# Three-slot rounded ring, four-unit user-term buffers, and a new order of matmuls per tile in the last group

A Trainium2 kernel in raw Bass, reviewed for correctness before it was run.

## The reference

~~~python
import numpy as np
import jax
import jax.numpy as jnp
def _softmax(x, axis=-1):
    return jax.nn.softmax(x, axis=axis)
def _gelu(x):
    return jax.nn.gelu(x, approximate=True)
def _silu(x):
    return jax.nn.silu(x)
def _sigmoid(x):
    return jax.nn.sigmoid(x)
def _layernorm(x, axis=-1, eps=1e-05):
    m = jnp.mean(x, axis=axis, keepdims=True)
    v = jnp.var(x, axis=axis, keepdims=True)
    return (x - m) / jnp.sqrt(v + eps)
def _scatter_add(tgt, idx, src, axis=0):
    return tgt.at[idx].add(src)
def _segment_sum(src, seg, n):
    return jax.ops.segment_sum(src, seg, n)
kernel_name = 'mk_adj_preln_d1_adj_r2_bb32ed'
def setup_inputs(seed: int=0):
    np.random.seed(seed)
    _w = jnp.asarray
    def _rec_inputs():
        import jax
        import jax.numpy as jnp
        _gk = jax.random.key(seed)
        x = -8.776e-05 + 1 * jax.random.normal(jax.random.fold_in(_gk, 1), (10000, 128), jnp.float32)
        _a = jax.random.bernoulli(jax.random.fold_in(_gk, 2), 0.0016, (10000, 10000))
        _a = jnp.logical_or(_a, jnp.eye(10000, dtype=bool))
        _af = _a.astype(jnp.float32)
        _af = _af * jax.random.uniform(jax.random.fold_in(_gk, 3), (10000, 10000), jnp.float32, 0.05, 1)
        adj = _af
        return (x, adj)
    x, adj = _rec_inputs()
    def _L0_gnn_setup():
        import jax, jax.numpy as jnp
        import numpy as np
        N_USER = 10000
        N_ITEM = 10000
        HID = 128
        key = jax.random.key(seed)
        k1, k2, k3, k4, k5, k6, k7 = jax.random.split(key, 7)
        scale = 1.0 / np.sqrt(HID)
        return {'user_feat': jax.random.normal(k1, (N_USER, HID), dtype=jnp.float32), 'item_feat': jax.random.normal(k2, (N_ITEM, HID), dtype=jnp.float32), 'adj': jax.random.uniform(k3, (N_USER, N_ITEM), dtype=jnp.float32), 'W_item': jax.random.uniform(k4, (HID, HID), dtype=jnp.float32, minval=-scale, maxval=scale), 'b_item': jax.random.uniform(k5, (HID,), dtype=jnp.float32, minval=-scale, maxval=scale), 'W_user': jax.random.uniform(k6, (HID, HID), dtype=jnp.float32, minval=-scale, maxval=scale), 'b_user': jax.random.uniform(k7, (HID,), dtype=jnp.float32, minval=-scale, maxval=scale)}
    _L0_gnn_all = _L0_gnn_setup()
    _L0_gnn_in = {k: v for k, v in _L0_gnn_all.items() if k in ('item_feat', 'W_item', 'b_item', 'W_user', 'b_user')}
    del _L0_gnn_all
    return {'x': x, 'adj': adj, 'L0_gnn_item_feat': _L0_gnn_in['item_feat'], 'L0_gnn_W_item': _L0_gnn_in['W_item'], 'L0_gnn_b_item': _L0_gnn_in['b_item'], 'L0_gnn_W_user': _L0_gnn_in['W_user'], 'L0_gnn_b_user': _L0_gnn_in['b_user']}
def reference(x, adj, L0_gnn_item_feat, L0_gnn_W_item, L0_gnn_b_item, L0_gnn_W_user, L0_gnn_b_user):
    import jax
    import jax.numpy as jnp
    def _L0_gnn_ref(user_feat, item_feat, adj, W_item, b_item, W_user, b_user):
        import jax, jax.numpy as jnp
        import numpy as np
        N_USER = 10000
        N_ITEM = 10000
        HID = 128
        h = item_feat @ W_item.T + b_item
        b = user_feat @ W_user.T + b_user
        return jax.nn.relu(adj @ h + b)
    h = jnp.maximum(_layernorm(x, axis=-1), 0.0)
    x = x + _L0_gnn_ref(h, L0_gnn_item_feat, adj, L0_gnn_W_item, L0_gnn_b_item, L0_gnn_W_user, L0_gnn_b_user)
    return x
_drawn_inputs = setup_inputs
def setup_inputs(seed=0):
    import zlib
    import numpy as np
    out = dict(_drawn_inputs(seed))
    spreads = {}
    factors = {}
    for name, (base, spread) in spreads.items():
        noise = np.random.default_rng([zlib.crc32(name.encode()), seed]).standard_normal(out[name].shape)
        drawn = base * np.exp(spread * noise) if base else spread * noise
        out[name] = jnp.asarray(drawn.astype(out[name].dtype))
    for name, factor in factors.items():
        out[name] = (out[name] * factor).astype(out[name].dtype)
    return out
~~~

## The kernel before

This version passed the check below.

~~~python
from contextlib import ExitStack
import concourse.bass as bass
from concourse import mybir
P = 128
N_USER = 10000
N_ITEM = 10000
HID = 128
EPS = 1e-5
ACC_BANKS = 4
BANK_PITCH = 512
SLOT_W = ACC_BANKS * BANK_PITCH
BANK_W = 512
GROUP_W = ACC_BANKS * BANK_W
GROUPS = -(-N_USER // GROUP_W)
LAST_BANK_W = N_USER - (GROUPS * ACC_BANKS - 1) * BANK_W
BLOCK = 32
SLICES = HID // BLOCK
UNIT_BLOCKS = BANK_W // BLOCK
GROUP_BLOCKS = GROUP_W // BLOCK
WARM_BLOCKS = P // BLOCK
RING_GAP = 96
CHUNKS = N_ITEM // P
REM = N_ITEM - CHUNKS * P
A_SLOTS = 8
S_SLOTS = 4
PAIR = 2
ROWS_BLOCK = 64
REM_ROWS = 3 * REM + 2
REM_HI = 2 * REM
DMA_SCRATCH = 8192
REM_AFTER = 30
TRIO = 3
TRIOS = CHUNKS // TRIO
TRIO_W = TRIO * P
H_BANKS = 2
LEAD = 2
ITEM_SLOTS = 2
PIECE_TRIOS = 2
PIECES = TRIOS // PIECE_TRIOS
PIECE_W = PIECE_TRIOS * TRIO_W
PIECE_TILES = PIECE_TRIOS * TRIO
UNITS = ACC_BANKS
BODY = 12
H_REM_AT = 28
BU_AT = 24
WU_AT = 38
FREE = 1
QUARTERED = 2
HALVED = 10
ROWS_AT = 14
SMALL_AFTER = 18
PARTS = ACC_BANKS - 1
GATHERS = 2 * SLICES - 1
WARM_FIRST = 7
WARM_THEN = 4
LAST_TILES = 3
assert 0 < LAST_BANK_W <= BANK_W <= BANK_PITCH and BANK_W % BLOCK == 0 and SLICES * BLOCK == P
assert CHUNKS % TRIO == 0 and PIECES * PIECE_TRIOS == TRIOS
assert REM_ROWS <= ROWS_BLOCK and PAIR * ROWS_BLOCK <= P and ACC_BANKS % PAIR == 0
F32 = mybir.dt.float32
F32R = mybir.dt.float32r
ALU = mybir.AluOpType
ACT = mybir.ActivationFunctionType
AX_X = mybir.AxisListType.X
SUM_EVERY = 2
REM_EVERY = 4
FIRST = {"sum": 22, "mean": 33, "centre": 34, "square": 37, "sum_squares": 38, "wide_every": 4, "eps": 55, "sqrt": 57, "root": 58,
         "norm": (59, 63, 67, 72), "turned": (61, 65, 70, 74), "turned_lo": (62, 66, 71, 75), "user": (66, 77),
         "rem_round": 48, "rem_subtract": 50, "rem": 56}
LATER = {"sum": 6, "mean": 18, "centre": 19, "square": 22, "sum_squares": 23, "wide_every": 5, "eps": 44, "sqrt": 46, "root": 47,
         "norm": (52, 57, 62, 68), "turned": (55, 60, 66, 71), "turned_lo": (56, 61, 67, 72), "user": (62, 74),
         "rem_round": 32, "rem_subtract": 35, "rem": 46}
X_AT = 14
AHEAD = 2
def unit_at(c, at, every):
    k, rest = divmod(c - at, every)
    return k if rest == 0 and 0 <= k < UNITS else None
def unit_in(c, tiles):
    return tiles.index(c) if c in tiles else None
def at_of(g, step):
    return (FIRST if g == 0 else LATER)[step]
def bank_w(g, k):
    return LAST_BANK_W if g == GROUPS - 1 and k == ACC_BANKS - 1 else BANK_W
def blocks(g, k):
    return slice(k * UNIT_BLOCKS, k * UNIT_BLOCKS + -(-bank_w(g, k) // BLOCK))
def parts_of(g, c):
    if g > 0 or c >= QUARTERED + HALVED:
        return 1
    return ACC_BANKS if c < QUARTERED else ACC_BANKS // 2
def parts_before(c):
    return sum(parts_of(0, i) - 1 for i in range(c))
def group_w(g):
    return sum(bank_w(g, k) for k in range(ACC_BANKS))
def graph_layer(nc, adj_tiles, adj_rem, item_t, x_slices, x_t, w_item_and_bias, w_user_t, b_user, out_t):
    with ExitStack() as ctx:
        def sb(name, shape, dt=F32):
            return ctx.enter_context(nc.sbuf_tensor(name, shape, dt))
        def sem(name):
            return ctx.enter_context(nc.semaphore(name))
        wi_bi = sb("wi_bi", [P, 2, HID])
        wi, bi = wi_bi[:, 0, :], wi_bi[:, 1, :]
        wu_at = nc.sbuf_base
        wu = sb("wu", [P, HID])
        wu_lo = nc.alloc_sbuf_tensor_at("wu_lo", [P, HID], F32R, offset=wu_at)
        wu_hi = sb("wu_hi", [P, HID], F32R)
        sb("gap", [P, RING_GAP])
        hi_ring = sb("hi_ring", [P, S_SLOTS, SLOT_W], F32R)
        h_hi = sb("h_hi", [P, CHUNKS, HID], F32R)
        h_lo = sb("h_lo", [P, CHUNKS, HID], F32R)
        ring_at = nc.sbuf_base
        a_ring = sb("a_ring", [P, A_SLOTS, SLOT_W])
        lo_ring = nc.alloc_sbuf_tensor_at("lo_ring", [P, A_SLOTS, SLOT_W], F32R, offset=ring_at)
        rem_at = nc.sbuf_base
        a_rem = sb("a_rem", [P, PAIR, BANK_W])
        rem_parts = sb("rem_parts", [P, PAIR, BANK_W], F32R)
        turned_hi = nc.alloc_sbuf_tensor_at("turned_hi", [P, PAIR, BANK_W], F32R, offset=rem_at)
        turned_lo = nc.alloc_sbuf_tensor_at("turned_lo", [P, PAIR, BANK_W], F32R, offset=rem_at + PAIR * BANK_W * 4)
        h_rem = sb("h_rem", [P, HID], F32R)
        bu = sb("bu", [1, HID])
        bu_hi = sb("bu_hi", [1, HID], F32R)
        bu_lo = sb("bu_lo", [1, HID], F32R)
        items = sb("items", [P, ITEM_SLOTS, PIECE_W])
        items_rem = sb("items_rem", [P, REM])
        h_full = sb("h_full", [P, H_BANKS, TRIO, HID])
        h_full_rem_at = nc.sbuf_base
        h_full_rem = sb("h_full_rem", [REM, HID])
        h_rem_lo = nc.alloc_sbuf_tensor_at("h_rem_lo", [REM, HID], F32R, offset=h_full_rem_at)
        y_at = nc.sbuf_base
        y = sb("y", [P, ACC_BANKS, BANK_W])
        gathered = nc.alloc_sbuf_tensor_at("gathered", [P, SLICES, GROUP_BLOCKS], F32, offset=y_at + PARTS * BANK_W * 4)
        rows = sb("rows", [P, GROUP_BLOCKS, BLOCK])
        normed_t = sb("normed_t", [P, UNIT_BLOCKS, BLOCK])
        squares = normed_t
        stat = sb("stat", [P, 5, GROUP_BLOCKS])
        sums, var, std, inv, root = (stat[:, i, :] for i in range(5))
        banks = [[ctx.enter_context(nc.psum_tensor(f"acc{half}{k}", [P, 512], F32)) for k in range(ACC_BANKS)] for half in range(2)]
        h_banks, h_rem_bank, warm_bank = banks[1][2:4], banks[1][1], banks[1][0]
        def acc_of(g):
            return banks[g % 2]
        def columns_of(blocks_tile):
            return blocks_tile[:, :, :].rearrange("p b i -> p (b i)")
        w_item_loaded = sem("w_item_loaded")
        user_loaded = sem("user_loaded")
        item_loaded = [sem(f"item_loaded{i}") for i in range(ITEM_SLOTS)]
        item_first_loaded = sem("item_first_loaded")
        item_rem_loaded = sem("item_rem_loaded")
        a_loaded = [sem(f"a_loaded{s}") for s in range(A_SLOTS)]
        part_hi = sem("part_hi")
        part_lo = sem("part_lo")
        rem_loaded = sem("rem_loaded")
        rem_moved = sem("rem_moved")
        rem_hi_set = sem("rem_hi_set")
        rem_lo_set = sem("rem_lo_set")
        h_rem_lo_set = sem("h_rem_lo_set")
        bu_hi_set = sem("bu_hi_set")
        bu_lo_set = sem("bu_lo_set")
        wu_hi_set = sem("wu_hi_set")
        wu_lo_set = sem("wu_lo_set")
        turned_hi_set = sem("turned_hi_set")
        turned_lo_set = sem("turned_lo_set")
        rows_loaded = [sem(f"rows_loaded{k}") for k in range(UNITS)]
        warm_set = sem("warm_set")
        sums_gathered = sem("sums_gathered")
        squares_gathered = sem("squares_gathered")
        h_first_done = sem("h_first_done")
        h_first_summed = sem("h_first_summed")
        h_first_hi_set = sem("h_first_hi_set")
        h_first_lo_set = sem("h_first_lo_set")
        h_done = sem("h_done")
        h_summed = sem("h_summed")
        h_hi_set = sem("h_hi_set")
        h_lo_set = sem("h_lo_set")
        h_rem_done = sem("h_rem_done")
        h_rem_summed = sem("h_rem_summed")
        rem_set = sem("rem_set")
        hi_written = sem("hi_written")
        lo_written = sem("lo_written")
        hi_used = [sem(f"hi_used{s}") for s in range(S_SLOTS)]
        chunk_used = [sem(f"chunk_used{s}") for s in range(S_SLOTS)]
        acc_done = sem("acc_done")
        y_ready = [sem(f"y_ready{k}") for k in range(ACC_BANKS)]
        stored = sem("stored")
        last_stored = sem("last_stored")
        rem_used = sem("rem_used")
        chain = sem("chain")
        summed = sem("summed")
        mean_ready = sem("mean_ready")
        centred_ready = sem("centred_ready")
        squares_ready = sem("squares_ready")
        squares_summed = sem("squares_summed")
        var_summed = sem("var_summed")
        var_ready = sem("var_ready")
        std_ready = sem("std_ready")
        root_ready = sem("root_ready")
        normed_ready = sem("normed_ready")
        normed_t_ready = sem("normed_t_ready")
        user_done = sem("user_done")
        x_loaded = sem("x_loaded")
        block = ctx.enter_context(nc.Block())
        @block.sync
        def _(sp):
            def load_piece(piece):
                slot = piece % ITEM_SLOTS
                if piece >= ITEM_SLOTS:
                    sp.wait_ge(h_done, PIECE_TRIOS * (piece - ITEM_SLOTS + 1))
                sp.dma_start(items[:, slot, :], item_t[:, piece * PIECE_W:(piece + 1) * PIECE_W]).then_inc(item_loaded[slot], 16)
            def load_tile(g, c):
                n = g * CHUNKS + c
                s, old = n % A_SLOTS, n - A_SLOTS
                if old >= 0:
                    sp.wait_ge(chunk_used[old % S_SLOTS], old // S_SLOTS + 1)
                sp.dma_start(a_ring[:, s, 0:group_w(g)], adj_tiles[n, :, 0:group_w(g)]).then_inc(a_loaded[s], 16)
            def load_rem(g):
                if g > 0:
                    sp.wait_ge(user_done, UNITS * g)
                for k in range(ACC_BANKS):
                    row, n = k % PAIR * ROWS_BLOCK, BANK_W
                    sp.dma_start(a_rem[row:row + REM_ROWS, k // PAIR, 0:n], adj_rem[g * ACC_BANKS + k, :, 0:n]).then_inc(rem_loaded, 16)
            def load_small():
                sp.dma_start(items_rem[:, :], item_t[:, CHUNKS * P:N_ITEM]).then_inc(item_rem_loaded, 16)
                sp.dma_start(wu[:, :], w_user_t).then_inc(user_loaded, 16)
                sp.dma_start(bu[:, :], b_user).then_inc(user_loaded, 16)
            def store(k):
                sp.wait_ge(y_ready[k], GROUPS)
                sp.dma_start(out_t[GROUPS - 1, :, k, 0:BANK_W], y[:, k, 0:BANK_W]).then_inc(last_stored, 16)
            sp.dma_start(items[:, 0, 0:TRIO_W], item_t[:, 0:TRIO_W]).then_inc(item_first_loaded, 16)
            load_tile(0, 0)
            sp.dma_start(items[:, 0, TRIO_W:PIECE_W], item_t[:, TRIO_W:PIECE_W]).then_inc(item_loaded[0], 16)
            load_tile(0, 1)
            load_tile(0, 2)
            load_piece(1)
            for c in range(3, A_SLOTS):
                if c == PIECE_TILES:
                    load_piece(2)
                load_tile(0, c)
            for g in range(GROUPS):
                for c in range(CHUNKS):
                    if g == 0 and c == SMALL_AFTER:
                        load_small()
                    if c == REM_AFTER:
                        load_rem(g)
                    if g == 0 and c % PIECE_TILES == 0 and 2 <= c // PIECE_TILES < PIECES - 1:
                        load_piece(c // PIECE_TILES + 1)
                    if g > 0 or c >= A_SLOTS:
                        load_tile(g, c)
            for k in range(PARTS):
                store(k)
            sp.wait_ge(last_stored, 16 * ACC_BANKS)
        @block.gpsimd
        def _(pool):
            nc.gpsimd.memset(normed_t[:, 0:WARM_BLOCKS, :], 1.0).then_inc(warm_set, 1)
            def load_rows(g, k):
                pool.dma_start(rows[:, blocks(g, k), :], x_slices[g, :, blocks(g, k), :]).then_inc(rows_loaded[k], 16)
            def load_x(g, k):
                pool.dma_start(y[:, k, 0:bank_w(g, k)], x_t[g, :, k, 0:bank_w(g, k)]).then_inc(x_loaded, 16)
            def gather(arrived):
                pool.dma_start(gathered[:, 0, :], sums[:, :]).then_inc(arrived, 16)
                for turn in range(1, SLICES):
                    at = turn * BLOCK
                    pool.dma_start(gathered[0:P - at, turn, :], sums[at:P, :]).then_inc(arrived, 16)
                    pool.dma_start(gathered[P - at:P, turn, :], sums[0:at, :]).then_inc(arrived, 16)
            def gather_sums(g):
                pool.wait_ge(summed, UNITS * (g + 1))
                gather(sums_gathered)
            def gather_squares(g):
                pool.wait_ge(mean_ready, g + 1)
                pool.wait_ge(squares_summed, UNITS * (g + 1))
                gather(squares_gathered)
            def move_rem_weights():
                pool.wait_ge(h_rem_lo_set, 1)
                pool.wait_ge(bu_hi_set, 1)
                pool.wait_ge(bu_lo_set, 1)
                for part in range(PAIR):
                    row = part * ROWS_BLOCK
                    pool.dma_start(h_rem[row + REM:row + 2 * REM, :], h_rem_lo[:, :]).then_inc(rem_moved, 16)
                    pool.dma_start(h_rem[row + 3 * REM:row + 3 * REM + 1, :], bu_hi[:, :]).then_inc(rem_moved, 16)
                    pool.dma_start(h_rem[row + 3 * REM + 1:row + 3 * REM + 2, :], bu_lo[:, :]).then_inc(rem_moved, 16)
            for g in range(GROUPS):
                if g > 0:
                    for k in range(ACC_BANKS):
                        pool.wait_ge(y_ready[k], g)
                        pool.dma_start(out_t[g - 1, :, k, :], y[:, k, :]).then_inc(stored, 16)
                    pool.wait_ge(stored, g * (16 * ACC_BANKS))
                if g == 0:
                    for k in range(UNITS):
                        pool.wait_ge(hi_written, ROWS_AT + SUM_EVERY * k)
                        load_rows(0, k)
                for k in range(UNITS):
                    if k == (1 if g == 0 else 0):
                        gather_sums(g)
                    if k == PARTS:
                        gather_squares(g)
                        pool.wait_ge(var_summed, g + 1)
                    pool.wait_ge(hi_written, g * CHUNKS + X_AT + k * BODY)
                    load_x(g, k)
                    if (g, k) == (0, 1):
                        move_rem_weights()
                if g + 1 < GROUPS:
                    for k in range(UNITS):
                        pool.wait_ge(normed_t_ready, g * UNITS + k + 1)
                        load_rows(g + 1, k)
        @block.scalar
        def _(act):
            act.dma_start(wi_bi[:, :, :], w_item_and_bias).then_inc(w_item_loaded, 16)
            def tile_there(g, c):
                n = g * CHUNKS + c
                act.wait_ge(a_loaded[n % A_SLOTS], (n // A_SLOTS + 1) * 16)
            def slot_free(g, c):
                n = g * CHUNKS + c
                if n >= S_SLOTS:
                    act.wait_ge(lo_written, n - S_SLOTS + 1)
                    act.wait_ge(hi_used[n % S_SLOTS], n // S_SLOTS)
            def round_hi(g, c):
                n, cols = g * CHUNKS + c, slice(0, group_w(g))
                tile_there(g, c)
                slot_free(g, c)
                nc.scalar.copy(hi_ring[:, n % S_SLOTS, cols], a_ring[:, n % A_SLOTS, cols]).then_inc(hi_written, 1)
            def round_part(c, part, parts):
                s, r, w = c % A_SLOTS, c % S_SLOTS, GROUP_W // parts
                if part == 0:
                    tile_there(0, c)
                    slot_free(0, c)
                cols = slice(part * w, (part + 1) * w)
                nc.scalar.copy(hi_ring[:, r, cols], a_ring[:, s, cols]).then_inc(part_hi if part < parts - 1 else hi_written, 1)
            def h_first_round_hi():
                act.wait_ge(h_first_summed, 1)
                nc.scalar.copy(h_hi[:, 0, :], h_full[:, 0, 0, :]).then_inc(h_first_hi_set, 1)
            def h_round_hi(trio):
                if trio == 0:
                    act.wait_ge(h_summed, 1)
                    nc.scalar.copy(h_hi[:, 1:TRIO, :], h_full[:, 0, 1:TRIO, :]).then_inc(h_hi_set, 1)
                    return
                act.wait_ge(h_summed, trio + 1)
                nc.scalar.copy(h_hi[:, trio * TRIO:(trio + 1) * TRIO, :], h_full[:, trio % H_BANKS, :, :]).then_inc(h_hi_set, 1)
            def h_rem_round():
                act.wait_ge(h_rem_summed, 1)
                for part in range(PAIR):
                    for at in (0, REM_HI):
                        row = part * ROWS_BLOCK + at
                        nc.scalar.copy(h_rem[row:row + REM, :], h_full_rem[:, :]).then_inc(rem_set, 1)
            def bu_round():
                act.wait_ge(user_loaded, 2 * 16)
                nc.scalar.copy(bu_hi[:, :], bu[:, :]).then_inc(bu_hi_set, 1)
            def wu_round():
                nc.scalar.copy(wu_hi[:, :], wu[:, :]).then_inc(wu_hi_set, 1)
            def left_over_round(g, part):
                if part == 0:
                    act.wait_ge(rem_loaded, (g + 1) * (16 * ACC_BANKS))
                    if g > 0:
                        act.wait_ge(rem_used, g)
                rows_p = slice(part * ROWS_BLOCK, part * ROWS_BLOCK + REM_ROWS)
                nc.scalar.copy(rem_parts[rows_p, :, :], a_rem[rows_p, :, :]).then_inc(rem_hi_set, 1)
            def turned_round(g, k):
                u, n = g * UNITS + k, bank_w(g, k)
                act.wait_ge(normed_t_ready, u + 1)
                if k < PAIR:
                    act.wait_ge(rem_used, g + 1)
                else:
                    act.wait_ge(user_done, u - PAIR + 1)
                nc.scalar.copy(turned_hi[:, k % PAIR, 0:n], columns_of(normed_t)[:, 0:n]).then_inc(turned_hi_set, 1)
            def square(g, k):
                u, b = g * UNITS + k, blocks(g, k)
                n = b.stop - b.start
                act.wait_ge(centred_ready, u + 1)
                if k > 0:
                    act.wait_ge(squares_summed, u)
                elif g > 0:
                    act.wait_ge(turned_lo_set, u)
                nc.scalar.activation(squares[:, 0:n, :], rows[:, b, :], ACT.Square).then_inc(squares_ready, 1)
            def root_of_var(g):
                act.wait_ge(var_ready, g + 1)
                nc.scalar.activation(std, var, ACT.Sqrt).then_inc(std_ready, 1)
            for g in range(GROUPS):
                for c in range(CHUNKS):
                    parts = parts_of(g, c)
                    if parts > 1:
                        for part in range(parts):
                            if c == 0 and part == 0:
                                h_first_round_hi()
                            if c == 0 and part == 2:
                                h_round_hi(0)
                            round_part(c, part, parts)
                    else:
                        round_hi(g, c)
                    if g == 0 and c in (1, 4):
                        h_round_hi(1 if c == 1 else 2)
                    if g == 0 and c % TRIO == 0 and c >= 2 * TRIO and c // TRIO + 1 < TRIOS:
                        h_round_hi(c // TRIO + 1)
                    if g == 0 and c == BU_AT:
                        bu_round()
                    if g == 0 and c == H_REM_AT + 4:
                        h_rem_round()
                    if g == 0 and c == WU_AT:
                        wu_round()
                    if c - at_of(g, "rem_round") in (0, REM_EVERY):
                        left_over_round(g, (c - at_of(g, "rem_round")) // REM_EVERY)
                    k = unit_at(c, at_of(g, "square"), at_of(g, "wide_every"))
                    if k is not None:
                        square(g, k)
                    if c == at_of(g, "sqrt"):
                        root_of_var(g)
                    k = unit_in(c, at_of(g, "turned"))
                    if k is not None:
                        turned_round(g, k)
            act.wait_ge(y_ready[PARTS], GROUPS)
            act.dma_start(out_t[GROUPS - 1, :, PARTS, 0:LAST_BANK_W], y[:, PARTS, 0:LAST_BANK_W]).then_inc(last_stored, 16)
        @block.vector
        def _(dve):
            def subtract_lo(g, c):
                n, cols = g * CHUNKS + c, slice(0, group_w(g))
                s, r = n % A_SLOTS, n % S_SLOTS
                dve.wait_ge(hi_written, n + 1)
                nc.vector.tensor_tensor(lo_ring[:, s, cols], a_ring[:, s, cols], hi_ring[:, r, cols], ALU.subtract).then_inc(lo_written, 1)
            def subtract_part(c, part, parts):
                s, r, w = c % A_SLOTS, c % S_SLOTS, GROUP_W // parts
                if part < parts - 1:
                    dve.wait_ge(part_hi, parts_before(c) + part + 1)
                else:
                    dve.wait_ge(hi_written, c + 1)
                cols = slice(part * w, (part + 1) * w)
                nc.vector.tensor_tensor(lo_ring[:, s, cols], a_ring[:, s, cols], hi_ring[:, r, cols],
                                        ALU.subtract).then_inc(part_lo if part < parts - 1 else lo_written, 1)
            def h_first_add_bias():
                dve.wait_ge(h_first_done, 1)
                nc.vector.tensor_tensor(h_full[:, 0, 0, :], h_rem_bank[:, 0:HID], bi, ALU.add).then_inc(h_first_summed, 1)
            def h_first_subtract_lo():
                dve.wait_ge(h_first_hi_set, 1)
                nc.vector.tensor_tensor(h_lo[:, 0, :], h_full[:, 0, 0, :], h_hi[:, 0, :], ALU.subtract).then_inc(h_first_lo_set, 1)
            def h_add_bias(trio):
                dve.wait_ge(h_done, trio + 1)
                if trio >= H_BANKS:
                    dve.wait_ge(h_lo_set, trio - H_BANKS + 1)
                if trio == 0:
                    nc.vector.tensor_tensor(h_full[:, 0, 1:TRIO, :], h_banks[0][:, HID:TRIO_W].rearrange("p (c d) -> p c d", d=HID),
                                            bi.unsqueeze(1).broadcast_to([P, TRIO - 1, HID]), ALU.add).then_inc(h_summed, 1)
                    return
                nc.vector.tensor_tensor(h_full[:, trio % H_BANKS, :, :],
                                        h_banks[trio % H_BANKS][:, 0:TRIO_W].rearrange("p (c d) -> p c d", d=HID),
                                        bi.unsqueeze(1).broadcast_to([P, TRIO, HID]), ALU.add).then_inc(h_summed, 1)
            def h_subtract_lo(trio):
                dve.wait_ge(h_hi_set, trio + 1)
                if trio == 0:
                    nc.vector.tensor_tensor(h_lo[:, 1:TRIO, :], h_full[:, 0, 1:TRIO, :], h_hi[:, 1:TRIO, :],
                                            ALU.subtract).then_inc(h_lo_set, 1)
                    return
                nc.vector.tensor_tensor(h_lo[:, trio * TRIO:(trio + 1) * TRIO, :], h_full[:, trio % H_BANKS, :, :],
                                        h_hi[:, trio * TRIO:(trio + 1) * TRIO, :], ALU.subtract).then_inc(h_lo_set, 1)
            def h_rem_add_bias():
                dve.wait_ge(h_rem_done, 1)
                nc.vector.tensor_tensor(h_full_rem[:, :], h_rem_bank[0:REM, 0:HID], bi[0:REM, :], ALU.add).then_inc(h_rem_summed, 1)
            def h_rem_subtract_lo():
                dve.wait_ge(rem_set, 2 * PAIR)
                nc.vector.tensor_tensor(h_rem_lo[:, :], h_full_rem[:, :], h_rem[0:REM, :], ALU.subtract).then_inc(h_rem_lo_set, 1)
            def bu_subtract_lo():
                dve.wait_ge(bu_hi_set, 1)
                nc.vector.tensor_tensor(bu_lo[:, :], bu[:, :], bu_hi[:, :], ALU.subtract).then_inc(bu_lo_set, 1)
            def wu_subtract_lo():
                dve.wait_ge(wu_hi_set, 1)
                nc.vector.tensor_tensor(wu_lo[:, :], wu[:, :], wu_hi[:, :], ALU.subtract).then_inc(wu_lo_set, 1)
            def left_over_subtract(g, part):
                rows_p = slice(part * ROWS_BLOCK + REM_HI, part * ROWS_BLOCK + REM_HI + REM)
                dve.wait_ge(rem_hi_set, g * PAIR + part + 1)
                nc.vector.tensor_tensor(rem_parts[rows_p, :, :], a_rem[rows_p, :, :], rem_parts[rows_p, :, :],
                                        ALU.subtract).then_inc(rem_lo_set, 1)
            def turned_subtract(g, k):
                u, n = g * UNITS + k, bank_w(g, k)
                dve.wait_ge(turned_hi_set, u + 1)
                if k >= PAIR:
                    dve.wait_ge(user_done, u - PAIR + 1)
                nc.vector.tensor_tensor(turned_lo[:, k % PAIR, 0:n], columns_of(normed_t)[:, 0:n], turned_hi[:, k % PAIR, 0:n],
                                        ALU.subtract).then_inc(turned_lo_set, 1)
            def sum_rows(g, k):
                b = blocks(g, k)
                dve.wait_ge(rows_loaded[k], 16 * (g + 1))
                nc.vector.reduce_sum(sums[:, b], rows[:, b, :], AX_X).then_inc(summed, 1)
            def mean_step(g):
                n = blocks(g, UNITS - 1).stop
                dve.wait_ge(sums_gathered, GATHERS * 16 * (g + 1))
                nc.vector.reduce_sum(inv[:, 0:n], gathered[:, :, 0:n].rearrange("p s b -> p b s"), AX_X).then_inc(mean_ready, 1)
            def wide(b):
                return [P, b.stop - b.start, BLOCK]
            def centre(g, k):
                b = blocks(g, k)
                dve.wait_ge(mean_ready, g + 1)
                nc.vector.scalar_tensor_tensor(out=rows[:, b, :], in0=inv[:, b].unsqueeze(2).broadcast_to(wide(b)), scalar=-1.0 / HID,
                                               in1=rows[:, b, :], op0=ALU.mult, op1=ALU.add).then_inc(centred_ready, 1)
            def sum_squares(g, k):
                u, b = g * UNITS + k, blocks(g, k)
                n = b.stop - b.start
                dve.wait_ge(squares_ready, u + 1)
                nc.vector.reduce_sum(sums[:, b], squares[:, 0:n, :], AX_X).then_inc(squares_summed, 1)
            def add_eps(g):
                n = blocks(g, UNITS - 1).stop
                dve.wait_ge(squares_gathered, GATHERS * 16 * (g + 1))
                nc.vector.reduce_sum(root[:, 0:n], gathered[:, :, 0:n].rearrange("p s b -> p b s"), AX_X).then_inc(var_summed, 1)
                dve.wait_ge(var_summed, g + 1)
                nc.vector.tensor_scalar(var[:, 0:n], root[:, 0:n], 1.0 / HID, EPS, ALU.mult, ALU.add).then_inc(var_ready, 1)
            steps = 4
            def root_step(g):
                dve.wait_ge(std_ready, g + 1)
                nc.vector.reciprocal(inv, std).then_inc(chain, 1)
                dve.wait_ge(chain, g * steps + 1)
                nc.vector.tensor_tensor(root, inv, var, ALU.mult).then_inc(chain, 1)
                dve.wait_ge(chain, g * steps + 2)
                nc.vector.tensor_tensor(inv, root, std, ALU.add).then_inc(chain, 1)
                dve.wait_ge(chain, g * steps + 3)
                nc.vector.tensor_scalar(root, inv, 0.5, None, ALU.mult).then_inc(chain, 1)
                dve.wait_ge(chain, g * steps + 4)
                nc.vector.reciprocal(inv, root).then_inc(root_ready, 1)
            def norm(g, k):
                u, b = g * UNITS + k, blocks(g, k)
                n = b.stop - b.start
                dve.wait_ge(root_ready, g + 1)
                nc.vector.scalar_tensor_tensor(out=rows[:, b, :], in0=rows[:, b, :], scalar=0.0,
                                               in1=inv[:, b].unsqueeze(2).broadcast_to(wide(b)), op0=ALU.max,
                                               op1=ALU.mult).then_inc(normed_ready, 1)
                dve.wait_ge(normed_ready, u + 1)
                nc.vector.transpose(normed_t[:, 0:n, :], rows[:, b, :]).then_inc(normed_t_ready, 1)
            def empty(g, k):
                cols = y[:, k, 0:bank_w(g, k)]
                dve.wait_ge(x_loaded, 16 * ACC_BANKS * (g + 1))
                if k < PARTS:
                    dve.wait_ge(acc_done, g * PARTS + k + 1)
                else:
                    n = (g + 1) * CHUNKS - 1
                    dve.wait_ge(chunk_used[n % S_SLOTS], n // S_SLOTS + 1)
                nc.vector.scalar_tensor_tensor(out=cols, in0=acc_of(g)[k][:, 0:bank_w(g, k)], scalar=0.0, in1=cols,
                                               op0=ALU.max, op1=ALU.add).then_inc(y_ready[k], 1)
            dve.wait_ge(w_item_loaded, 16)
            h_first_add_bias()
            h_add_bias(0)
            for g in range(GROUPS):
                for c in range(CHUNKS):
                    parts = parts_of(g, c)
                    if parts > 1:
                        for part in range(parts):
                            if c == 0 and part == 0:
                                h_first_subtract_lo()
                            if c == 0 and part == 3:
                                h_subtract_lo(0)
                            subtract_part(c, part, parts)
                            if c == 1 and part == parts // 2 - 1:
                                h_add_bias(1)
                    else:
                        subtract_lo(g, c)
                    if g == 0:
                        if c == 2:
                            h_subtract_lo(1)
                        if c == 3:
                            h_add_bias(2)
                        if c == 4:
                            h_subtract_lo(2)
                            h_add_bias(3)
                        if c % TRIO == 0 and c >= 2 * TRIO and c // TRIO + 1 < TRIOS:
                            h_subtract_lo(c // TRIO + 1)
                        piece_at, part = c // PIECE_TILES * PIECE_TILES, c % PIECE_TILES - 1
                        if part in range(PIECE_TRIOS) and PIECE_TILES <= c < (PIECES - 1) * PIECE_TILES:
                            h_add_bias(piece_at // TRIO + LEAD + part)
                        if c == BU_AT + 1:
                            bu_subtract_lo()
                        if c == H_REM_AT + 1:
                            h_rem_add_bias()
                        if c == H_REM_AT + 5:
                            h_rem_subtract_lo()
                    elif c == AHEAD - 1:
                        empty(g - 1, 0)
                        empty(g - 1, 1)
                    elif c == AHEAD:
                        empty(g - 1, 2)
                        empty(g - 1, 3)
                    if g == 0 and c == WU_AT + 1:
                        wu_subtract_lo()
                    if c - at_of(g, "rem_subtract") in (0, REM_EVERY):
                        left_over_subtract(g, (c - at_of(g, "rem_subtract")) // REM_EVERY)
                    if c == at_of(g, "mean"):
                        mean_step(g)
                    if c == at_of(g, "eps"):
                        add_eps(g)
                    if c == at_of(g, "root"):
                        root_step(g)
                    k = unit_at(c, at_of(g, "sum"), SUM_EVERY)
                    if k is not None:
                        sum_rows(g, k)
                    k = unit_at(c, at_of(g, "centre"), at_of(g, "wide_every"))
                    if k is not None:
                        centre(g, k)
                    k = unit_at(c, at_of(g, "sum_squares"), at_of(g, "wide_every"))
                    if k is not None:
                        sum_squares(g, k)
                    k = unit_in(c, at_of(g, "norm"))
                    if k is not None:
                        norm(g, k)
                    k = unit_in(c, at_of(g, "turned_lo"))
                    if k is not None:
                        turned_subtract(g, k)
            for k in range(ACC_BANKS):
                empty(GROUPS - 1, k)
        @block.tensor
        def _(pe):
            def warm(times):
                for _ in range(times):
                    warm_in = normed_t[:, 0:WARM_BLOCKS, :].rearrange("p b i -> p (b i)")
                    nc.tensor.matmul(warm_bank[:, 0:P], warm_in, warm_in, start=True, stop=True, skip_group_check=True)
            def h_trio(trio):
                piece, part = divmod(trio, PIECE_TRIOS)
                slot, bank = piece % ITEM_SLOTS, h_banks[trio % H_BANKS]
                if trio == 0:
                    pe.wait_ge(item_first_loaded, 16)
                else:
                    pe.wait_ge(item_loaded[slot], 16 * (piece // ITEM_SLOTS + 1))
                if trio >= H_BANKS:
                    pe.wait_ge(h_summed, trio - H_BANKS + 1)
                for m in range(TRIO):
                    at = part * TRIO_W + m * P
                    out = h_rem_bank[:, 0:HID] if trio == 0 and m == 0 else bank[:, m * HID:(m + 1) * HID]
                    last = nc.tensor.matmul(out, items[:, slot, at:at + P], wi,
                                            start=(m == 0 or (trio, m) == (0, 1)), stop=True, skip_group_check=True)
                    if trio == 0 and m == 0:
                        last.then_inc(h_first_done, 1)
                last.then_inc(h_done, 1)
            def h_rem_product():
                pe.wait_ge(item_rem_loaded, 16)
                nc.tensor.matmul(h_rem_bank[0:REM, 0:HID], items_rem[:, :], wi,
                                 start=True, stop=True, skip_group_check=True).then_inc(h_rem_done, 1)
            def user_parts(g, k):
                u, n, out = g * UNITS + k, bank_w(g, k), acc_of(g)[k]
                if u == 0:
                    pe.wait_ge(wu_lo_set, 1)
                pe.wait_ge(turned_hi_set, u + 1)
                nc.tensor.matmul(out[:, 0:n], wu_lo[:, :], turned_hi[:, k % PAIR, 0:n], start=False, stop=False, skip_group_check=True)
                nc.tensor.matmul(out[:, 0:n], wu_hi[:, :], turned_hi[:, k % PAIR, 0:n], start=False, stop=False, skip_group_check=True)
                pe.wait_ge(turned_lo_set, u + 1)
                nc.tensor.matmul(out[:, 0:n], wu_hi[:, :], turned_lo[:, k % PAIR, 0:n], start=False, stop=False,
                                 skip_group_check=True).then_inc(user_done, 1)
            def left_over(g):
                if g == 0:
                    pe.wait_ge(rem_set, 2 * PAIR)
                    pe.wait_ge(rem_moved, 16 * 3 * PAIR)
                pe.wait_ge(rem_lo_set, PAIR * (g + 1))
                for k in range(ACC_BANKS):
                    row, n = k % PAIR * ROWS_BLOCK, bank_w(g, k)
                    rows_k = slice(row, row + REM_ROWS)
                    last = nc.tensor.matmul(acc_of(g)[k][:, 0:n], h_rem[rows_k, :], rem_parts[rows_k, k // PAIR, 0:n],
                                            start=False, stop=False, skip_group_check=True)
                last.then_inc(rem_used, 1)
            def tile(g, c, over=range(ACC_BANKS)):
                n, acc = g * CHUNKS + c, acc_of(g)
                s, r = n % A_SLOTS, n % S_SLOTS
                parts = parts_of(g, c)
                def of_rounded(k):
                    part, within = divmod(k, ACC_BANKS // parts)
                    if within == 0 and part < parts - 1:
                        pe.wait_ge(part_hi, parts_before(c) + part + 1)
                    elif within == 0:
                        pe.wait_ge(hi_written, n + 1)
                    if c == 0 and g > 1:
                        pe.wait_ge(y_ready[k], g - 1)
                    hi, out = hi_ring[:, r, k * BANK_W:k * BANK_W + bank_w(g, k)], acc[k][:, 0:bank_w(g, k)]
                    nc.tensor.matmul(out, h_lo[:, c, :], hi, start=(c == 0), stop=False, skip_group_check=True)
                    last = nc.tensor.matmul(out, h_hi[:, c, :], hi, start=False, stop=False, skip_group_check=True)
                    if k == PARTS:
                        last.then_inc(hi_used[r], 1)
                def of_remainder(k):
                    part, within = divmod(k, ACC_BANKS // parts)
                    if within == 0 and part < parts - 1:
                        pe.wait_ge(part_lo, parts_before(c) + part + 1)
                    elif within == 0:
                        pe.wait_ge(lo_written, n + 1)
                    lo = lo_ring[:, s, k * BANK_W:k * BANK_W + bank_w(g, k)]
                    last = nc.tensor.matmul(acc[k][:, 0:bank_w(g, k)], h_hi[:, c, :], lo, start=False, stop=(c == CHUNKS - 1),
                                            skip_group_check=True)
                    if k == PARTS:
                        last.then_inc(chunk_used[r], 1)
                    elif c == CHUNKS - 1:
                        last.then_inc(acc_done, 1)
                if g < GROUPS - 1:
                    for k in over:
                        of_rounded(k)
                    for k in over:
                        of_remainder(k)
                else:
                    for k in over:
                        of_rounded(k)
                        of_remainder(k)
            pe.wait_ge(warm_set, 1)
            warm(WARM_FIRST)
            pe.wait_ge(w_item_loaded, 16)
            h_trio(0)
            warm(WARM_THEN)
            for g in range(GROUPS):
                if g == 1:
                    pe.wait_ge(h_summed, TRIOS)
                    pe.wait_ge(h_rem_summed, 1)
                for c in range(CHUNKS):
                    if g == 0:
                        if c == 1:
                            h_trio(1)
                        if c in (TRIO, TRIO + 1):
                            h_trio(c - 1)
                        if c % PIECE_TILES == 0 and PIECE_TILES <= c < (PIECES - 1) * PIECE_TILES:
                            for part in range(PIECE_TRIOS):
                                h_trio(c // TRIO + LEAD + part)
                        if c == H_REM_AT:
                            h_rem_product()
                    pair = unit_in(c, at_of(g, "user"))
                    if pair is not None:
                        for k in range(pair * PAIR, (pair + 1) * PAIR):
                            user_parts(g, k)
                    if c == at_of(g, "rem"):
                        left_over(g)
                    if g == 0 and c == 0:
                        pe.wait_ge(h_first_lo_set, 1)
                    elif g == 0 and (c == 1 or c % TRIO == 0):
                        pe.wait_ge(h_lo_set, c // TRIO + 1)
                    if g < GROUPS - 1 or c < CHUNKS - LAST_TILES:
                        tile(g, c)
            for c in range(CHUNKS - LAST_TILES, CHUNKS):
                tile(GROUPS - 1, c, range(PARTS))
            for c in range(CHUNKS - LAST_TILES, CHUNKS):
                tile(GROUPS - 1, c, range(PARTS, ACC_BANKS))
def kernel(x, adj, L0_gnn_item_feat, L0_gnn_W_item, L0_gnn_b_item, L0_gnn_W_user, L0_gnn_b_user):
    import numpy as np
    import concourse.bacc as bacc
    from concourse.bass_utils import run_bass_kernel_spmd
    x, adj = np.asarray(x), np.asarray(adj)
    full = CHUNKS * P
    tiles = np.zeros((GROUPS * GROUP_W, CHUNKS, P), np.float32)
    tiles[:N_USER] = adj[:, :full].reshape(N_USER, CHUNKS, P)
    left = np.zeros((GROUPS * GROUP_W, REM), np.float32)
    left[:N_USER] = adj[:, full:]
    left_rows = np.ones((GROUPS * ACC_BANKS, REM_ROWS, BANK_W), np.float32)
    for part in range(3):
        left_rows[:, part * REM:(part + 1) * REM] = left.reshape(GROUPS * ACC_BANKS, BANK_W, REM).transpose(0, 2, 1)
    x_padded = np.zeros((GROUPS * GROUP_W, HID), np.float32)
    x_padded[:N_USER] = x
    arrays = {
        "adj_tiles": tiles.reshape(GROUPS, GROUP_W, CHUNKS, P).transpose(0, 2, 3, 1).reshape(GROUPS * CHUNKS, P, GROUP_W),
        "adj_rem": left_rows,
        "item_t": np.asarray(L0_gnn_item_feat).T,
        "x_slices": x_padded.reshape(GROUPS, GROUP_BLOCKS, BLOCK, SLICES, BLOCK).transpose(0, 3, 2, 1, 4).reshape(GROUPS, P, GROUP_BLOCKS, BLOCK),
        "x_t": x_padded.reshape(GROUPS, ACC_BANKS, BANK_W, HID).transpose(0, 3, 1, 2),
        "w_item_and_bias": np.stack([np.asarray(L0_gnn_W_item).T, np.tile(np.asarray(L0_gnn_b_item).reshape(1, HID), (P, 1))], axis=1),
        "w_user_t": np.asarray(L0_gnn_W_user).T,
        "b_user": np.asarray(L0_gnn_b_user).reshape(1, HID),
    }
    nc = bacc.Bacc("TRN2", target_bir_lowering=False, num_devices=1, dynamic_dma_scratch_size=DMA_SCRATCH)
    given, args = {}, []
    for name, a in arrays.items():
        a = np.ascontiguousarray(a)
        given[f"in_{name}"] = a
        args.append(nc.dram_tensor(f"in_{name}", a.shape, mybir.dt.from_np(a.dtype), kind="ExternalInput").ap())
    out_t = nc.dram_tensor("out_t", (GROUPS, HID, ACC_BANKS, BANK_W), F32, kind="ExternalOutput").ap()
    graph_layer(nc, *args, out_t)
    r = run_bass_kernel_spmd(nc, [given], core_ids=[0])
    return np.ascontiguousarray(r.results[0]["out_t"].transpose(0, 2, 3, 1).reshape(GROUPS * GROUP_W, HID)[:N_USER])
~~~

## The change

The change takes 8 KiB per partition from the rounded-adjacency ring (`S_SLOTS` from 4 to 3). It spends that on a full four-unit `turned_hi`/`turned_lo`, so the user product of a group runs in one burst of `UNITS` instead of two pairs that reuse buffers. In the last group each call of `tile` now runs all its rounded products before its remainder products, with the narrow bank first where the call covers all four banks. `hi_used` is raised at whichever product then comes last.

~~~diff
--- before.py
+++ after.py
@@ -21,9 +21,9 @@
 RING_GAP = 96
 CHUNKS = N_ITEM // P
 REM = N_ITEM - CHUNKS * P
 A_SLOTS = 8
-S_SLOTS = 4
+S_SLOTS = 3
 PAIR = 2
 ROWS_BLOCK = 64
 REM_ROWS = 3 * REM + 2
 REM_HI = 2 * REM
@@ -64,12 +64,12 @@
 AX_X = mybir.AxisListType.X
 SUM_EVERY = 2
 REM_EVERY = 4
 FIRST = {"sum": 22, "mean": 33, "centre": 34, "square": 37, "sum_squares": 38, "wide_every": 4, "eps": 55, "sqrt": 57, "root": 58,
-         "norm": (59, 63, 67, 72), "turned": (61, 65, 70, 74), "turned_lo": (62, 66, 71, 75), "user": (66, 77),
+         "norm": (59, 63, 68, 73), "turned": (61, 65, 70, 75), "turned_lo": (62, 66, 71, 76), "user": 77,
          "rem_round": 48, "rem_subtract": 50, "rem": 56}
 LATER = {"sum": 6, "mean": 18, "centre": 19, "square": 22, "sum_squares": 23, "wide_every": 5, "eps": 44, "sqrt": 46, "root": 47,
-         "norm": (52, 57, 62, 68), "turned": (55, 60, 66, 71), "turned_lo": (56, 61, 67, 72), "user": (62, 74),
+         "norm": (52, 57, 62, 67), "turned": (54, 59, 64, 69), "turned_lo": (55, 60, 65, 70), "user": 72,
          "rem_round": 32, "rem_subtract": 35, "rem": 46}
 X_AT = 14
 AHEAD = 2
 def unit_at(c, at, every):
@@ -112,10 +112,10 @@
         lo_ring = nc.alloc_sbuf_tensor_at("lo_ring", [P, A_SLOTS, SLOT_W], F32R, offset=ring_at)
         rem_at = nc.sbuf_base
         a_rem = sb("a_rem", [P, PAIR, BANK_W])
         rem_parts = sb("rem_parts", [P, PAIR, BANK_W], F32R)
-        turned_hi = nc.alloc_sbuf_tensor_at("turned_hi", [P, PAIR, BANK_W], F32R, offset=rem_at)
-        turned_lo = nc.alloc_sbuf_tensor_at("turned_lo", [P, PAIR, BANK_W], F32R, offset=rem_at + PAIR * BANK_W * 4)
+        turned_hi = nc.alloc_sbuf_tensor_at("turned_hi", [P, UNITS, BANK_W], F32R, offset=rem_at)
+        turned_lo = sb("turned_lo", [P, UNITS, BANK_W], F32R)
         h_rem = sb("h_rem", [P, HID], F32R)
         bu = sb("bu", [1, HID])
         bu_hi = sb("bu_hi", [1, HID], F32R)
         bu_lo = sb("bu_lo", [1, HID], F32R)
@@ -352,13 +352,10 @@
                 nc.scalar.copy(rem_parts[rows_p, :, :], a_rem[rows_p, :, :]).then_inc(rem_hi_set, 1)
             def turned_round(g, k):
                 u, n = g * UNITS + k, bank_w(g, k)
                 act.wait_ge(normed_t_ready, u + 1)
-                if k < PAIR:
-                    act.wait_ge(rem_used, g + 1)
-                else:
-                    act.wait_ge(user_done, u - PAIR + 1)
-                nc.scalar.copy(turned_hi[:, k % PAIR, 0:n], columns_of(normed_t)[:, 0:n]).then_inc(turned_hi_set, 1)
+                act.wait_ge(rem_used, g + 1)
+                nc.scalar.copy(turned_hi[:, k, 0:n], columns_of(normed_t)[:, 0:n]).then_inc(turned_hi_set, 1)
             def square(g, k):
                 u, b = g * UNITS + k, blocks(g, k)
                 n = b.stop - b.start
                 act.wait_ge(centred_ready, u + 1)
@@ -464,11 +461,11 @@
                                         ALU.subtract).then_inc(rem_lo_set, 1)
             def turned_subtract(g, k):
                 u, n = g * UNITS + k, bank_w(g, k)
                 dve.wait_ge(turned_hi_set, u + 1)
-                if k >= PAIR:
-                    dve.wait_ge(user_done, u - PAIR + 1)
-                nc.vector.tensor_tensor(turned_lo[:, k % PAIR, 0:n], columns_of(normed_t)[:, 0:n], turned_hi[:, k % PAIR, 0:n],
+                if g > 0:
+                    dve.wait_ge(user_done, g * UNITS)
+                nc.vector.tensor_tensor(turned_lo[:, k, 0:n], columns_of(normed_t)[:, 0:n], turned_hi[:, k, 0:n],
                                         ALU.subtract).then_inc(turned_lo_set, 1)
             def sum_rows(g, k):
                 b = blocks(g, k)
                 dve.wait_ge(rows_loaded[k], 16 * (g + 1))
@@ -626,12 +623,12 @@
                 u, n, out = g * UNITS + k, bank_w(g, k), acc_of(g)[k]
                 if u == 0:
                     pe.wait_ge(wu_lo_set, 1)
                 pe.wait_ge(turned_hi_set, u + 1)
-                nc.tensor.matmul(out[:, 0:n], wu_lo[:, :], turned_hi[:, k % PAIR, 0:n], start=False, stop=False, skip_group_check=True)
-                nc.tensor.matmul(out[:, 0:n], wu_hi[:, :], turned_hi[:, k % PAIR, 0:n], start=False, stop=False, skip_group_check=True)
+                nc.tensor.matmul(out[:, 0:n], wu_lo[:, :], turned_hi[:, k, 0:n], start=False, stop=False, skip_group_check=True)
+                nc.tensor.matmul(out[:, 0:n], wu_hi[:, :], turned_hi[:, k, 0:n], start=False, stop=False, skip_group_check=True)
                 pe.wait_ge(turned_lo_set, u + 1)
-                nc.tensor.matmul(out[:, 0:n], wu_hi[:, :], turned_lo[:, k % PAIR, 0:n], start=False, stop=False,
+                nc.tensor.matmul(out[:, 0:n], wu_hi[:, :], turned_lo[:, k, 0:n], start=False, stop=False,
                                  skip_group_check=True).then_inc(user_done, 1)
             def left_over(g):
                 if g == 0:
                     pe.wait_ge(rem_set, 2 * PAIR)
@@ -657,9 +654,9 @@
                         pe.wait_ge(y_ready[k], g - 1)
                     hi, out = hi_ring[:, r, k * BANK_W:k * BANK_W + bank_w(g, k)], acc[k][:, 0:bank_w(g, k)]
                     nc.tensor.matmul(out, h_lo[:, c, :], hi, start=(c == 0), stop=False, skip_group_check=True)
                     last = nc.tensor.matmul(out, h_hi[:, c, :], hi, start=False, stop=False, skip_group_check=True)
-                    if k == PARTS:
+                    if k == (PARTS if g < GROUPS - 1 or len(over) == 1 else PARTS - 1):
                         last.then_inc(hi_used[r], 1)
                 def of_remainder(k):
                     part, within = divmod(k, ACC_BANKS // parts)
                     if within == 0 and part < parts - 1:
@@ -675,14 +672,13 @@
                         last.then_inc(acc_done, 1)
                 if g < GROUPS - 1:
                     for k in over:
                         of_rounded(k)
-                    for k in over:
-                        of_remainder(k)
                 else:
-                    for k in over:
+                    for k in sorted(over, key=lambda k: k != PARTS):
                         of_rounded(k)
-                        of_remainder(k)
+                for k in over:
+                    of_remainder(k)
             pe.wait_ge(warm_set, 1)
             warm(WARM_FIRST)
             pe.wait_ge(w_item_loaded, 16)
             h_trio(0)
@@ -701,11 +697,10 @@
                             for part in range(PIECE_TRIOS):
                                 h_trio(c // TRIO + LEAD + part)
                         if c == H_REM_AT:
                             h_rem_product()
-                    pair = unit_in(c, at_of(g, "user"))
-                    if pair is not None:
-                        for k in range(pair * PAIR, (pair + 1) * PAIR):
+                    if c == at_of(g, "user"):
+                        for k in range(UNITS):
                             user_parts(g, k)
                     if c == at_of(g, "rem"):
                         left_over(g)
                     if g == 0 and c == 0:
~~~

## The check

The check is the build for the chip, then a run in the instruction-level simulator with its race detector on. The run must end, and the outputs must be finite and agree with the reference within bounds. The ways it can end:

A. it passes
B. a data race: two accesses to the same memory (SBUF, PSUM or DRAM) that nothing orders, a PSUM bank conflict among them
C. a semaphore race: a wait that different increments can meet, or an increment or clear that is not ordered with a wait and can change what the wait sees
D. deadlock or hang: instructions wait on each other for ever, whether the build finds the cycle, the simulator stops, or the run times out
E. NaN or inf turns up in an output or on the way
F. wrong values: finite, but they differ from the reference by more than the check allows
G. a read of memory that was never written or still holds another tile's data, or an access out of bounds
H. the build refuses the kernel: no space, an operand or instruction that the hardware rules do not allow, or a check of the builder such as low-precision accumulation
I. the chip stops the program with an error

## The review, before the run

**SBUF space.** `hi_ring` shrinks from 32768 to 24576 bytes per partition, and the new `turned_lo` takes 4·512·4 = 8192. The total stays about 220352 bytes, under 224 KiB less the 8192 of `DMA_SCRATCH`. `turned_hi` is now 8192 bytes at `rem_at`, exactly `a_rem` plus `rem_parts`. Safe.

**`turned_hi` over `a_rem` and `rem_parts`.**
- Every unit waits `act.wait_ge(rem_used, g + 1)`. That follows the left-over matmuls, which themselves follow `rem_lo_set`, so the old contents are dead.
- In the other direction, `load_rem(g)` waits `user_done` ≥ `UNITS * g`, and `left_over_round` waits for those loads. PE and DVE reads of `turned_hi` from the previous group are therefore finished. Safe.

**`turned_lo`.** It is rewritten after `dve.wait_ge(user_done, g * UNITS)`. In group 0 there is no earlier reader. Safe.

**`normed_t`.** DVE runs `turned_lo` before the next `norm`: 62<63, 66<68, 71<73 in FIRST, and 55<57, 60<62, 65<67 in LATER. `turned_subtract` has already waited for ACT's read. `square(g, 0)` still waits for all of the last group's `turned_lo_set`. Safe.

**Deadlock with three slots.**
- ACT at tile n needs the rounded products and the remainder of tile n-3.
- PE's burst at c = 77 needs DVE's work at 76 and ACT's at 75. In LATER, 72 needs 70 and 69. Neither needs ACT beyond c+2.
- The h-trio steps of group 0 wait only on earlier or equal tile indices. No cycle found.

**Counts.**
- 78 is a multiple of 3, so each slot sees 26 tiles per group.
- The final `empty` waits `chunk_used[2]` ≥ 130, and tiles 2, 5, …, 389 give exactly 130.
- Tiles 387–389 raise `hi_used` twice each, but the last waits on it concern tiles 384–386, which raise it once each after all four banks. Harmless.

**PSUM.** Bank 3 at c = 0 of group 4 still has its own `y_ready[3]` wait, and each bank's `start=True` clears only itself. Safe.

**Least trusted place: the new order in the last group.** The loop is `for k in sorted(over, key=lambda k: k != PARTS): of_rounded(k)`. For `range(4)` this gives 3, 0, 1, 2. The wait for ACT's rounded tile sits inside `of_rounded`, guarded by `within`:

`part, within = divmod(k, ACC_BANKS // parts)` … `elif within == 0: pe.wait_ge(hi_written, n + 1)`

In group 4 `parts` is 1, so k = 3 gives `divmod(3, 4)` = (0, 3). No wait is issued. The two matmuls of bank 3 read `hi_ring[:, r, 1536:1808]` first, and only k = 0 afterwards waits for `hi_written`.

Take n = 312 (g = 4, c = 0, slot 0).
- ACT's write of the slot waits for tile 309 and then raises `hi_written` to 313.
- The last ring wait PE made was `lo_written` ≥ 312 for tile 311, which proves only `hi_written` ≥ 312.
- `y_ready[3]` ≥ 3 concerns the accumulator of group 2 and says nothing about this slot.
- Nothing orders ACT's write of slot 0 before PE's read of it. If PE is ahead, it multiplies tile 309's columns.

The same holds for every tile c = 0…74 of group 4. The burst at c = 72 waits only on work placed at c ≤ 70, so it does not help. The old order began at k = 0, so its wait covered bank 3. The final three tiles are safe: their first pass starts at k = 0, and the bank-3 pass comes after those waits.

If ACT happens to run ahead, the numbers come out right, yet the two accesses stay unordered and the race detector should report them. Wrong values need PE to catch up with ACT.

Chances: A 5%, B 87%, C 2%, D 2%, E 0.5%, F 2%, G 0.5%, H 0.8%, I 0.2%.

Forecast: B

## The result

The version failed with a data race.

~~~text
RaceCondition: Single-core race (core 0)
READ(hi_ring) without proper synchronization with prior op WRITE(hi_ring) which is Activation instruction #407, but this READ is only synchronized with Activation instructions through #406.
Prior Instruction I-2550 : ACT TensorCopy wait:S[hi_used0]>=104 out=[dt.float32r@hi_ring_set:[[6144, 128], [1, 1808]]] in=[dt.float32@a_ring_set:[[16384, 128], [1, 1808]]]  update:S[hi_written]++1
Current Instruction I-8948 :  PE Matmult wait:S[y_ready3]>=3 out=[dt.float32@acc03_set:[[512, 128], [1, 272]]] in=[dt.float32r@hi_ring_set+1536:[[6144, 128], [1, 272]], dt.float32r@h_lo_set:[[9984, 128], [1, 128]]] start_tensor_calc=True stop_tensor_calc=False tile_size=(128, 128) tile_position=(0, 0) 
~~~

## The repair

A later version passed the same check. Against the failing version:

~~~diff
--- before.py
+++ after.py
@@ -655,7 +655,7 @@
                     hi, out = hi_ring[:, r, k * BANK_W:k * BANK_W + bank_w(g, k)], acc[k][:, 0:bank_w(g, k)]
                     nc.tensor.matmul(out, h_lo[:, c, :], hi, start=(c == 0), stop=False, skip_group_check=True)
                     last = nc.tensor.matmul(out, h_hi[:, c, :], hi, start=False, stop=False, skip_group_check=True)
-                    if k == (PARTS if g < GROUPS - 1 or len(over) == 1 else PARTS - 1):
+                    if k == (PARTS if g < GROUPS - 1 else PARTS - 1):
                         last.then_inc(hi_used[r], 1)
                 def of_remainder(k):
                     part, within = divmod(k, ACC_BANKS // parts)
@@ -674,6 +674,7 @@
                     for k in over:
                         of_rounded(k)
                 else:
+                    pe.wait_ge(hi_written, n + 1)
                     for k in sorted(over, key=lambda k: k != PARTS):
                         of_rounded(k)
                 for k in over:
~~~

## Which parts matter

Each of these was run through the same check:

- only the part of the repair at lines 658 to 658 (from `if k == (PARTS if g < GROUPS - 1 or len(over) == 1 else PARTS - 1):`) of the failing version: failed with a data race, as before
- only the part of the repair at lines 677 to 677 (from `for k in sorted(over, key=lambda k: k != PARTS):`) of the failing version: passed the check

## Why

The fault is in the new order of the last group, together with a wait whose place depends on that order. `tile` now runs `for k in sorted(over, key=lambda k: k != PARTS): of_rounded(k)` when g is 4. For `range(ACC_BANKS)` this gives k = 3, 0, 1, 2.

The wait on ACT's rounded tile stands inside `of_rounded`:

- `part, within = divmod(k, ACC_BANKS // parts)`
- `elif within == 0:` and under it `pe.wait_ge(hi_written, n + 1)`

In group 4 `parts` is 1. So k = 3 gives `divmod(3, 4)` = (0, 3), and no wait on `hi_written` is issued. The two products of bank 3 are emitted first, and only k = 0 waits for `hi_written` afterwards. Before the change the order began at k = 0, so its wait covered the later banks.

The message points to tile n = 4 · 78 + 0 = 312:

- The write waits `S[hi_used0]>=104`. `slot_free` asks `hi_used[n % S_SLOTS]` for `n // S_SLOTS`, and 312 is slot 0 with 312 // 3 = 104.
- Its width of 1808 is 3 · 512 + 272, which is `group_w(4)`.
- The read is `hi_ring_set+1536` with 272 columns, which is k = 3 of the last group. It uses `h_lo_set` at offset 0, so c = 0.
- Its only printed wait is `S[y_ready3]>=3`, from `pe.wait_ge(y_ready[k], g - 1)`. That count belongs to DVE's emptying of bank 3 for group 2, and says nothing of slot 0.

PE's newest knowledge of ACT comes from tile 311. `of_remainder(0)` waited for `lo_written` ≥ 312, and DVE's subtraction waited for `hi_written` ≥ 312. This orders PE after ACT's copy of tile 311 but not after that of tile 312.

In ACT's code the copy of tile 312 directly follows that of tile 311, because no step falls after the tile at c = 77. This agrees with "only synchronized with Activation instructions through #406" for a write numbered #407. A count also agrees if ACT's opening `dma_start` is numbered and the numbers begin at 1: 1 + 138 in group 0 + 3 · 89 = 406 before tile 312.

The repair's `pe.wait_ge(hi_written, n + 1)` before the sorted loop removes the fault. For n = 312 it waits for 313, a count raised by ACT's copy itself on completion. Every rounded product of a last-group tile then follows the write. This is a real ordering, not a silenced check. The run with only this part passed.

The other part, which drops `or len(over) == 1`, has nothing to do with the race, and alone it failed as before. It removes a second increment of `hi_used` in the final bank-3 pass over tiles 387–389. No later ACT write waits for that increment.

The passing run with the added wait alone keeps `S_SLOTS = 3`, the four-unit `turned_hi` and `turned_lo`, and the single burst of user products. None of these is the cause.

By the code the same missing wait applies to each full tile of group 4, c = 0 to 74. The tool reports only one read. The output does not show whether the values in the failing run would have been wrong. It calls the write the "prior" operation, so ACT may well have been ahead. A loop that begins at k = 0 should also restore the order, provided `hi_used` is then raised at k = 3 again (not run).

## On a chip

Yes, it could do harm: if PE reaches bank 3 of tile 312 before ACT has rewritten slot 0, it multiplies tile 309's rounded columns and gives finite wrong sums with no error. "Trainium Architecture — The Big Picture" says that engines run in parallel, synchronize only through semaphores, and that unsynchronized access to the same memory is a real hazard. How often PE would really be ahead is not shown.

## The review in hindsight

The review named the fault and chose the right letter. The deciding step was to evaluate the guard for the first k of the new order: "k = 3 gives `divmod(3, 4)` = (0, 3). No wait is issued." It then asked whether some other wait already covered the write. It followed `lo_written` ≥ 312 back to `hi_written` ≥ 312, and set aside `y_ready[3]` ≥ 3 as a count about the accumulator. The trip it worked out, n = 312 in slot 0, is the one in the tool message.

It also judged the double increment of `hi_used` on tiles 387–389 harmless. The run with only that part of the repair agrees that it is not the race. The three-slot ring and the four-unit buffers, which it closed as safe, stand unchanged in the passing version.

## What to carry to other kernels

When a loop is reordered, find every wait inside its body that is issued only for certain indices, and evaluate that condition for the index that now comes first. For the first read, name the exact semaphore count that proves the producer's write of this trip, not the last one. A wait that serves the whole loop is safer in front of it, where the order of trips cannot bypass it.
